# First version of a fused GNN-plus-expert-FFN kernel: split-precision aggregation, expert bucketing in DRAM, and a pipelined per-expert second phase

A Trainium2 kernel in raw Bass, reviewed for correctness before it was run.

## The reference

~~~python
import numpy as np
import jax
import jax.numpy as jnp
def _softmax(x, axis=-1):
    return jax.nn.softmax(x, axis=axis)
def _gelu(x):
    return jax.nn.gelu(x, approximate=True)
def _silu(x):
    return jax.nn.silu(x)
def _sigmoid(x):
    return jax.nn.sigmoid(x)
def _layernorm(x, axis=-1, eps=1e-05):
    m = jnp.mean(x, axis=axis, keepdims=True)
    v = jnp.var(x, axis=axis, keepdims=True)
    return (x - m) / jnp.sqrt(v + eps)
def _scatter_add(tgt, idx, src, axis=0):
    return tgt.at[idx].add(src)
def _segment_sum(src, seg, n):
    return jax.ops.segment_sum(src, seg, n)
kernel_name = 'mk_adj_ffn_d1_adj_r2_488191'
def setup_inputs(seed: int=0):
    np.random.seed(seed)
    _w = jnp.asarray
    def _rec_inputs():
        import jax
        import jax.numpy as jnp
        _gk = jax.random.key(seed)
        x = -0.0005207 + 1.001 * jax.random.normal(jax.random.fold_in(_gk, 1), (8192, 128), jnp.float32)
        _a = jax.random.bernoulli(jax.random.fold_in(_gk, 2), 0.000488281, (8192, 8192))
        _a = jnp.logical_or(_a, jnp.eye(8192, dtype=bool))
        _af = _a.astype(jnp.float32)
        _af = _af / jnp.maximum(_af.sum(-1, keepdims=True), 1.0)
        adj = _af
        return (x, adj)
    x, adj = _rec_inputs()
    def _L0_gnn_setup():
        import jax, jax.numpy as jnp
        import numpy as np
        N = 4096
        IN_DIM = 128
        OUT_DIM = 128
        key = jax.random.key(seed)
        k1, k2, k3 = jax.random.split(key, 3)
        features = jax.random.normal(k1, (N, IN_DIM), dtype=jnp.float32)
        A = jax.random.uniform(k2, (N, N), dtype=jnp.float32)
        A = A / jnp.sum(A, axis=-1, keepdims=True)
        weight = jax.random.normal(k3, (IN_DIM * 2, OUT_DIM), dtype=jnp.float32) * np.sqrt(6.0 / (IN_DIM * 2 + OUT_DIM))
        bias = jnp.zeros((OUT_DIM,), dtype=jnp.float32)
        return {'features': features, 'A': A, 'weight': weight, 'bias': bias}
    _L0_gnn_all = _L0_gnn_setup()
    _L0_gnn_in = {k: v for k, v in _L0_gnn_all.items() if k in ('weight', 'bias')}
    del _L0_gnn_all
    def _L0_ffn_setup():
        import jax, jax.numpy as jnp
        import numpy as np
        C = 128
        HID = 512
        E = 8
        TEMP = 1.0
        key = jax.random.key(seed)
        ks = jax.random.split(key, 7)
        x = jax.random.normal(ks[0], (8, 8192, C), dtype=jnp.float32)
        W1 = jax.random.normal(ks[1], (C, HID), dtype=jnp.float32) * 0.02
        b1 = jnp.zeros((HID,), dtype=jnp.float32)
        Wg = jax.random.normal(ks[2], (HID, E), dtype=jnp.float32) * 0.02
        bg = jnp.zeros((E,), dtype=jnp.float32)
        Wd = jax.random.normal(ks[3], (E, HID, C), dtype=jnp.float32) * 0.02
        bd = jnp.zeros((E, C), dtype=jnp.float32)
        return {'x': x, 'W1': W1, 'b1': b1, 'Wg': Wg, 'bg': bg, 'Wd': Wd, 'bd': bd}
    _L0_ffn_all = _L0_ffn_setup()
    _L0_ffn_in = {k: v for k, v in _L0_ffn_all.items() if k in ('W1', 'b1', 'Wg', 'bg', 'Wd', 'bd')}
    del _L0_ffn_all
    return {'x': x, 'adj': adj, 'L0_gnn_weight': _L0_gnn_in['weight'], 'L0_gnn_bias': _L0_gnn_in['bias'], 'L0_ffn_W1': _L0_ffn_in['W1'], 'L0_ffn_b1': _L0_ffn_in['b1'], 'L0_ffn_Wg': _L0_ffn_in['Wg'], 'L0_ffn_bg': _L0_ffn_in['bg'], 'L0_ffn_Wd': _L0_ffn_in['Wd'], 'L0_ffn_bd': _L0_ffn_in['bd']}
def reference(x, adj, L0_gnn_weight, L0_gnn_bias, L0_ffn_W1, L0_ffn_b1, L0_ffn_Wg, L0_ffn_bg, L0_ffn_Wd, L0_ffn_bd):
    import jax
    import jax.numpy as jnp
    def _L0_gnn_ref(features, A, weight, bias):
        import jax, jax.numpy as jnp
        import numpy as np
        N = 4096
        IN_DIM = 128
        OUT_DIM = 128
        agg_feats = jnp.matmul(A, features)
        cat_feats = jnp.concatenate([features, agg_feats], axis=-1)
        out = jnp.einsum('nd,df->nf', cat_feats, weight)
        return jax.nn.relu(out + bias)
    def _L0_ffn_ref(x, W1, b1, Wg, bg, Wd, bd):
        import jax, jax.numpy as jnp
        import numpy as np
        C = 128
        HID = 512
        E = 8
        TEMP = 1.0
        orig_shape = x.shape
        xf = x.reshape(-1, orig_shape[-1])
        H = jax.nn.gelu(xf @ W1 + b1, approximate=False)
        probs = jax.nn.softmax((H @ Wg + bg) / TEMP, axis=-1)
        assign = jnp.argmax(probs, axis=-1)
        out = jnp.zeros_like(xf)
        for e in range(Wd.shape[0]):
            y = H @ Wd[e] + bd[e]
            sel = (assign == e)[:, None]
            out = out + jnp.where(sel, probs[:, e:e + 1] * y, 0.0)
        return out.reshape(orig_shape)
    x = x + _L0_gnn_ref(_layernorm(x, axis=-1), adj, L0_gnn_weight, L0_gnn_bias)
    x = x + _L0_ffn_ref(_layernorm(x, axis=-1)[None], L0_ffn_W1, L0_ffn_b1, L0_ffn_Wg, L0_ffn_bg, L0_ffn_Wd, L0_ffn_bd)[0]
    return x
_drawn_inputs = setup_inputs
def setup_inputs(seed=0):
    import zlib
    import numpy as np
    out = dict(_drawn_inputs(seed))
    spreads = {'L0_gnn_bias': (0.0, 0.1),
     'L0_ffn_b1': (0.0, 0.8),
     'L0_ffn_bg': (0.0, 0.628),
     'L0_ffn_bd': (0.0, 0.8)}
    factors = {'L0_ffn_W1': 7.651, 'L0_ffn_Wg': 7.237, 'L0_ffn_Wd': 8.0}
    for name, (base, spread) in spreads.items():
        noise = np.random.default_rng([zlib.crc32(name.encode()), seed]).standard_normal(out[name].shape)
        drawn = base * np.exp(spread * noise) if base else spread * noise
        out[name] = jnp.asarray(drawn.astype(out[name].dtype))
    for name, factor in factors.items():
        out[name] = (out[name] * factor).astype(out[name].dtype)
    return out
~~~

## The kernel

A first version; none has passed the check yet.

The kernel runs both layers in one launch with hand-placed semaphores. Phase one normalises x, projects it, aggregates through the adjacency matrix with hi/lo float32r products, routes each token to its top expert and scatters the token rows into per-expert buckets in DRAM. Phase two walks 72 bucket tiles in 36 pairs, recomputes the hidden layer, applies only the chosen expert, and scatters finished rows to the output. Row loads, transposes, GELU, expert products and stores of successive pairs are overlapped through four row slots and two-deep work buffers.

~~~python
from contextlib import ExitStack
import concourse.bass as bass
from concourse import mybir
F32 = mybir.dt.float32
F32R = mybir.dt.float32r
BF16 = mybir.dt.bfloat16
I32 = mybir.dt.int32
U32 = mybir.dt.uint32
ALU = mybir.AluOpType
ACT = mybir.ActivationFunctionType
AX_X = mybir.AxisListType.X
P = 128
N = 8192
D = 128
HID = 512
E = 8
BT = 4
BN = BT * P
NB = N // BN
KH = HID // P
G = 4
NC = N // P // G
RAW = 4
HL = 2
XS = 4
REGION = N + P
ROW = D + 4
DUMMY = E * REGION
MAXT = N // P + E
assert MAXT % 8 == 0
PAIRS = MAXT // 2
EPS = 1e-5
QUAD = 4
C_ID, C_TRI, C_ONE = 0, P, 2 * P
C_IOTA = 3 * P
C_BASE = C_IOTA + E
C_HALF = C_BASE + E + 1
C_E = C_HALF + BT
C_P = C_E + BT * E
C_J = C_P + 1
C_LEN = C_J + MAXT
def kernel_body(nc, x, adj, w12, gnn_b, w1, b1, wg, bg, wd, bd, consts, tokens, out):
    with ExitStack() as ctx:
        def sb(name, shape, dt=F32, stack=ctx):
            return stack.enter_context(nc.sbuf_tensor(name, shape, dt))
        def sem(name):
            return ctx.enter_context(nc.semaphore(name))
        buckets = nc.dram_tensor("buckets", [DUMMY + P, ROW], F32, kind="Internal").ap()
        ps = ctx.enter_context(nc.psum_tensor("ps", [P, 8, 512], F32))
        AGG, TB, HB, GB, ZB = 0, 2, 3, 5, 6
        H2B, T2B, YB = 0, 4, 6
        cst = sb("cst", [P, C_LEN])
        tri = sb("tri", [P, P], BF16)
        ones = sb("ones", [P, P], BF16)
        w1h = sb("w1h", [P, HID], F32R)
        w1l = sb("w1l", [P, HID], F32R)
        b1c = sb("b1c", [P, KH])
        run = sb("run", [P, E + 1])
        ident = cst[:, C_ID:C_ID + P]
        one = ExitStack()
        raw = sb("raw", [P, RAW, G * BN], stack=one)
        zh = sb("zh", [P, N], F32R, one)
        zl = sb("zl", [P, N], F32R, one)
        hi = sb("hi", [P, HL, G * BN], F32R, one)
        lo = sb("lo", [P, HL, G * BN], F32R, one)
        u = sb("u", [P, N], F32, one)
        xg = sb("xg", [P, XS, BN], F32, one)
        hid = sb("hid", [P, KH, BN], F32, one)
        w1raw = hid[:, 0, :]
        turned = sb("turned", [P, BN], F32, one)
        pre = sb("pre", [P, BN], F32, one)
        xn = sb("xn", [P, BT, D], F32, one)
        xh = sb("xh", [P, BN], F32R, one)
        xl = sb("xl", [P, BN], F32R, one)
        rows = sb("rows", [P, 2, BT, ROW], F32, one)
        padrows = sb("padrows", [P, ROW], F32, one)
        w12s = sb("w12s", [P, 2 * D], F32, one)
        wgs = sb("wgs", [P, KH, E], F32, one)
        gbb = sb("gbb", [P, D], F32, one)
        bgb = sb("bgb", [P, E], F32, one)
        tok = sb("tok", [P, N // P], I32, one)
        st = sb("st", [P, BT, 6], F32, one)
        ms = sb("ms", [P, BT], F32, one)
        md = sb("md", [P, BT], F32, one)
        vs = sb("vs", [P, BT], F32, one)
        ve = sb("ve", [P, BT], F32, one)
        rs = sb("rs", [P, BT], F32, one)
        nm = sb("nm", [P, BT], F32, one)
        lg = sb("lg", [P, BT, E], F32, one)
        mx = sb("mx", [P, BT], F32, one)
        df = sb("df", [P, BT, E], F32, one)
        ex = sb("ex", [P, BT, E], F32, one)
        cand = sb("cand", [P, BT, E], F32, one)
        first = sb("first", [P, BT], F32, one)
        oh = sb("oh", [P, BT, E], BF16, one)
        sm = sb("sm", [P, BT], F32, one)
        place = sb("place", [P, BT, E], F32, one)
        slotf = sb("slotf", [P, BT], F32, one)
        slot = sb("slot", [P, 2, BT], U32, one)
        padslot = sb("padslot", [P, E + 1], U32, one)
        one.close()
        two = ctx
        wdraw = sb("wdraw", [P, KH * E * D], F32, two)
        rows2 = sb("rows2", [P, QUAD, 2, ROW], F32, two)
        tail0 = sb("tail0", [P, 2, 2 * D], F32, two)
        nt = sb("nt", [P, E], F32, two)
        cnt = sb("cnt", [P, E], I32, two)
        cnt2 = sb("cnt2", [P, E], I32, two)
        end = sb("end", [P, E], F32, two)
        past = sb("past", [P, MAXT, E], F32, two)
        pastn = sb("pastn", [P, MAXT, E], F32, two)
        ej = sb("ej", [P, MAXT], F32, two)
        sj = sb("sj", [P, MAXT], F32, two)
        used = sb("used", [P, MAXT], F32, two)
        rj = sb("rj", [P, MAXT], F32, two)
        tab = sb("tab", [P, 2, MAXT], I32, two)
        fill = sb("fill", [P, (RAW * G * BN - KH * E * D - QUAD * 2 * ROW - 4 * D - 4 * E
                               - 2 * MAXT * E - 6 * MAXT)], F32, two)
        wdh = sb("wdh", [P, KH, E * D], F32R, two)
        wdl = sb("wdl", [P, KH, E * D], F32R, two)
        bdb = sb("bdb", [P, E * D], F32, two)
        xh2 = sb("xh2", [P, 2, 2 * P], F32R, two)
        xl2 = sb("xl2", [P, 2, 2 * P], F32R, two)
        hid2 = sb("hid2", [P, KH, 2 * P], F32, two)
        hh = sb("hh", [P, 2, KH, 2 * P], F32R, two)
        hl = sb("hl", [P, 2, KH, 2 * P], F32R, two)
        y2 = sb("y2", [P, 2, D], F32, two)
        o2 = sb("o2", [P, 2, 2, D], F32, two)
        raw_in = [sem(f"raw_in{s}") for s in range(RAW)]
        xg_in = [sem(f"xg_in{s}") for s in range(XS)]
        cst_in, w_in = sem("cst_in"), sem("w_in")
        cast_done, w1h_done, w1l_done, pad_done = sem("cast_done"), sem("w1h_done"), sem("w1l_done"), sem("pad_done")
        hi_done, lo_done, chunk_done = sem("hi_done"), sem("lo_done"), sem("chunk_done")
        bn_done, parts_done, var_done = sem("bn_done"), sem("parts_done"), sem("var_done")
        ve_done, rs_done = sem("ve_done"), sem("rs_done")
        nm_done, xn_done, xnt_done = sem("nm_done"), sem("xn_done"), sem("xnt_done")
        turned_done, zu_done, zh_done, zl_done = sem("turned_done"), sem("zu_done"), sem("zh_done"), sem("zl_done")
        agt_done, ag_turned, pre_done, x2_done = sem("agt_done"), sem("ag_turned"), sem("pre_done"), sem("x2_done")
        xh_done, xl_done, h_done, gelu_done = sem("xh_done"), sem("xl_done"), sem("h_done"), sem("gelu_done")
        gate_done, lg_done, mx_done, df_done = sem("gate_done"), sem("lg_done"), sem("mx_done"), sem("df_done")
        ex_done, less_done, cand_done, first_done = sem("ex_done"), sem("less_done"), sem("cand_done"), sem("first_done")
        oh_done, sum_done, prob_done, count_done = sem("oh_done"), sem("sum_done"), sem("prob_done"), sem("count_done")
        at_done, pick_done, slotf_done, slot_done = sem("at_done"), sem("pick_done"), sem("slotf_done"), sem("slot_done")
        run_done, scattered = sem("run_done"), sem("scattered")
        padslot_done, padded, step_done, tab_done = sem("padslot_done"), sem("padded"), sem("step_done"), sem("tab_done")
        wd_in, bd_in, wdh_done, wdl_done = sem("wd_in"), sem("bd_in"), sem("wdh_done"), sem("wdl_done")
        rows_in = [sem(f"rows_in{s}") for s in range(QUAD)]
        n2_done, t2_done, xh2_done, xl2_done = sem("n2_done"), sem("t2_done"), sem("xh2_done"), sem("xl2_done")
        h2_done, gelu2_done, hh_done, hl_done = sem("h2_done"), sem("gelu2_done"), sem("hh_done"), sem("hl_done")
        y_done, yb_done = sem("y_done"), sem("yb_done")
        o_done = [sem(f"o_done{s}") for s in range(QUAD)]
        stored = [sem("stored0"), sem("stored1")]
        def ln_index(q):
            return q + NC
        block = ctx.enter_context(nc.Block())
        @block.sync
        def _(sp):
            def load_x(slot_, g, nth):
                sp.dma_start(xg[:, slot_, :], x[bass.ds(g * P, P), :]).then_inc(xg_in[slot_], 16)
            def load_chunk(b, c):
                if not (isinstance(b, int) and b == 0 and c < RAW):
                    sp.wait_ge(lo_done, b * NC + (c - RAW + 1))
                sp.dma_start(raw[:, c % RAW, :], adj[bass.ds((b * NC + c) * P, P), :]).then_inc(raw_in[c % RAW], 16)
            sp.dma_start(cst[:], consts).then_inc(cst_in, 16)
            for g in range(XS):
                load_x(g, g, 0)
            sp.dma_start(w12s[:], w12).then_inc(w_in, 16)
            sp.dma_start(gbb[:], gnn_b.partition_broadcast(P)).then_inc(w_in, 16)
            sp.dma_start(bgb[:], bg.partition_broadcast(P)).then_inc(w_in, 16)
            sp.dma_start(w1raw, w1).then_inc(w_in, 16)
            sp.dma_start(wgs[:].rearrange("p k e -> p (k e)"), wg).then_inc(w_in, 16)
            sp.dma_start(b1c[:], b1).then_inc(w_in, 16)
            sp.dma_start(tok[:], tokens).then_inc(w_in, 16)
            for c in range(NC):
                load_chunk(0, c)
                g = c + XS
                if g < NC:
                    sp.wait_ge(xn_done, g - XS + 1)
                    load_x(g % XS, g, g // XS)
            def block_loads(b, s):
                for c in range(NC):
                    load_chunk(b, c)
                    if c == 0:
                        if isinstance(b, int):
                            sp.wait_ge(xn_done, NC)
                            if b >= 3:
                                sp.wait_ge(x2_done, b - 2)
                        else:
                            sp.wait_ge(x2_done, b - 2)
                        load_x(s, b - 1, 0)
            block_loads(1, 0)
            block_loads(2, 1)
            with sp.Fori(1, NB // 2 - 1) as i:
                block_loads(i * 2 + 1, 0)
                block_loads(i * 2 + 2, 1)
            block_loads(NB - 1, 0)
            sp.wait_ge(x2_done, NB - 2)
            load_x(1, NB - 1, 0)
            sp.wait_ge(lo_done, NB * NC)
            sp.dma_start(wdraw[:], wd).then_inc(wd_in, 16)
            sp.wait_ge(chunk_done, NB * NC)
            sp.dma_start(bdb[:], bd.partition_broadcast(P)).then_inc(bd_in, 16)
            def load_rows(k, nth, i):
                for t in range(2):
                    r = sp.value_load(tab[0:1, 0, bass.ds(i * 2 + t, 1)], min_val=0, max_val=DUMMY)
                    sp.dma_start(rows2[:, k, t, :], buckets[bass.ds(r, P), :]).then_inc(rows_in[k], 16)
            sp.wait_ge(tab_done, 1)
            sp.wait_ge(scattered, 16 * BT * NB)
            sp.wait_ge(padded, 16 * (E + 1))
            for k in range(QUAD):
                load_rows(k, 0, k)
            with sp.Fori(1, PAIRS // QUAD) as i:
                for k in range(QUAD):
                    sp.wait_ge(stored[k % 2], i * (16 * QUAD) + 32 * (k // 2) + 32 - 16 * QUAD)
                    load_rows(k, 0, i * QUAD + k)
        @block.scalar
        def _(act):
            def split_hi(b, c):
                act.wait_ge(raw_in[c % RAW], (b * (NC // RAW) + c // RAW + 1) * 16)
                if not (isinstance(b, int) and b == 0 and c < HL):
                    act.wait_ge(chunk_done, b * NC + (c - HL + 1))
                act.copy(hi[:, c % HL, :], raw[:, c % RAW, :]).then_inc(hi_done, 1)
            act.wait_ge(w_in, 16 * 7)
            act.copy(w1h[:], w1raw).then_inc(w1h_done, 1)
            def turned_copy(g):
                act.wait_ge(xnt_done, g + 1)
                if g >= 1:
                    act.wait_ge(zu_done, g)
                act.copy(turned[:], ps[:, TB, :]).then_inc(turned_done, 1)
            def z_hi(g):
                act.wait_ge(zu_done, g + 1)
                act.copy(zh[:, g * BN:(g + 1) * BN].rearrange("p (t d) -> p t d", t=BT),
                         ps[:, ZB:ZB + 2, :].rearrange("p a (b d) -> p (a b) d", b=4)[:, 1::2, :]).then_inc(zh_done, 1)
            turned_copy(0)
            turned_copy(1)
            for c in range(NC):
                z_hi(c)
                if c + 2 < NC:
                    turned_copy(c + 2)
                split_hi(0, c)
            def aggregate_copy(q, s):
                act.wait_ge(chunk_done, q * NC + NC)
                act.copy(turned[:], ps[:, AGG + s, :]).then_inc(agt_done, 1)
            def ln_hi(q):
                act.wait_ge(xnt_done, ln_index(q) + 1)
                act.copy(xh[:], ps[:, TB, :]).then_inc(xh_done, 1)
            def gelu(q, h):
                act.wait_ge(h_done, q * KH + (h + 1))
                act.activation(hid[:, h, :], ps[:, HB + h % 2, :], ACT.Gelu, bias=b1c[:, h:h + 1]).then_inc(gelu_done, 1)
            def behind(q, s, c):
                if c == 1:
                    aggregate_copy(q, s)
                if c == 9:
                    ln_hi(q)
                if c == 12:
                    gelu(q, 0)
                    gelu(q, 1)
                if c == 14:
                    gelu(q, 2)
                    gelu(q, 3)
            def body(b, s):
                for c in range(NC):
                    behind(b - 1, 1 - s, c)
                    split_hi(b, c)
            body(1, 1)
            with act.Fori(1, NB // 2) as i:
                body(i * 2, 0)
                body(i * 2 + 1, 1)
            for c in range(NC):
                behind(NB - 1, (NB - 1) % 2, c)
            act.wait_ge(wd_in, 16)
            act.wait_ge(chunk_done, NB * NC)
            act.copy(wdh[:].rearrange("p k n -> p (k n)"), wdraw[:]).then_inc(wdh_done, 1)
            def ln_hi2(i, s):
                act.wait_ge(t2_done, i + 1)
                act.copy(xh2[:, s, :], ps[:, T2B + s, 0:2 * P]).then_inc(xh2_done, 1)
            def gelu2(i, s):
                act.wait_ge(h2_done, i + 1)
                if not (isinstance(i, int) and i == 0):
                    act.wait_ge(hl_done, i)
                for h in range(KH):
                    act.activation(hid2[:, h, :], ps[:, H2B + 2 * s + h // 2, (h % 2) * 2 * P:(h % 2 + 1) * 2 * P],
                                   ACT.Gelu, bias=b1c[:, h:h + 1]).then_inc(gelu2_done, 1)
                act.wait_ge(gelu2_done, i * KH + KH)
                if not (isinstance(i, int) and i < 2):
                    act.wait_ge(y_done, i - 1)
                act.copy(hh[:, s, :, :], hid2[:]).then_inc(hh_done, 1)
            ln_hi2(0, 0)
            ln_hi2(1, 1)
            gelu2(0, 0)
            ln_hi2(2, 0)
            gelu2(1, 1)
            ln_hi2(3, 1)
            with act.Fori(1, PAIRS // 2 - 1) as i:
                gelu2(i * 2, 0)
                ln_hi2(i * 2 + 2, 0)
                gelu2(i * 2 + 1, 1)
                ln_hi2(i * 2 + 3, 1)
            gelu2(PAIRS - 2, 0)
            gelu2(PAIRS - 1, 1)
        @block.vector
        def _(dve):
            dve.wait_ge(cst_in, 16)
            nc.vector.tensor_copy(tri[:], cst[:, C_TRI:C_TRI + P])
            nc.vector.tensor_copy(ones[:], cst[:, C_ONE:C_ONE + P])
            nc.vector.tensor_copy(run[:], cst[:, C_BASE:C_BASE + E + 1]).then_inc(cast_done, 1)
            def split_lo(b, c):
                dve.wait_ge(hi_done, b * NC + (c + 1))
                nc.vector.tensor_tensor(lo[:, c % HL, :], raw[:, c % RAW, :], hi[:, c % HL, :].bitcast(F32),
                                        ALU.subtract).then_inc(lo_done, 1)
            def ln_stats(n, tile):
                for t in range(BT):
                    last = nc.vector.bn_stats(st[:, t, :], tile(t))
                last.then_inc(bn_done, 1)
                dve.wait_ge(bn_done, n + 1)
                nc.vector.tensor_tensor(ms[:], st[:, :, 1], st[:, :, 4], ALU.add)
                nc.vector.tensor_tensor(md[:], st[:, :, 1], st[:, :, 4], ALU.subtract)
                nc.vector.tensor_tensor(vs[:], st[:, :, 2], st[:, :, 5], ALU.add).then_inc(parts_done, 1)
                dve.wait_ge(parts_done, n + 1)
                nc.vector.scalar_tensor_tensor(out=md[:], in0=md[:], scalar=0.25, in1=md[:],
                                               op0=ALU.mult, op1=ALU.mult)
                nc.vector.tensor_scalar(vs[:], vs[:], 1.0 / D, EPS, ALU.mult, ALU.add).then_inc(var_done, 1)
                dve.wait_ge(var_done, n + 1)
                nc.vector.tensor_tensor(ve[:], md[:], vs[:], ALU.add).then_inc(ve_done, 1)
            def ln_apply(n, tile):
                dve.wait_ge(rs_done, n + 1)
                nc.vector.scalar_tensor_tensor(out=nm[:], in0=ms[:], scalar=-0.5, in1=rs[:],
                                               op0=ALU.mult, op1=ALU.mult).then_inc(nm_done, 1)
                dve.wait_ge(nm_done, n + 1)
                if not (isinstance(n, int) and n == 0):
                    dve.wait_ge(xnt_done, n)
                for t in range(BT):
                    last = nc.vector.tensor_scalar(xn[:, t, :], tile(t), rs[:, t:t + 1], nm[:, t:t + 1],
                                                   ALU.mult, ALU.add)
                last.then_inc(xn_done, 1)
            def x_tile(g):
                return lambda t: xg[:, g % XS, t * D:(t + 1) * D]
            def start_stats(g):
                dve.wait_ge(xg_in[g % XS], 16 * (g // XS + 1))
                ln_stats(g, x_tile(g))
            def z_lo(g):
                dve.wait_ge(zh_done, g + 1)
                zu = ps[:, ZB:ZB + 2, :].rearrange("p a (b d) -> p (a b) d", b=4)
                nc.vector.tensor_tensor(u[:, g * BN:(g + 1) * BN].rearrange("p (t d) -> p t d", t=BT), zu[:, 0::2, :],
                                        gbb[:].unsqueeze(1).to_broadcast([P, BT, D]), ALU.add)
                sl = slice(g * BN, (g + 1) * BN)
                nc.vector.tensor_tensor(zl[:, sl].rearrange("p (t d) -> p t d", t=BT), zu[:, 1::2, :],
                                        zh[:, sl].bitcast(F32).rearrange("p (t d) -> p t d", t=BT),
                                        ALU.subtract).then_inc(zl_done, 1)
            dve.wait_ge(w1h_done, 1)
            nc.vector.tensor_tensor(w1l[:], w1raw, w1h[:].bitcast(F32), ALU.subtract).then_inc(w1l_done, 1)
            start_stats(0)
            ln_apply(0, x_tile(0))
            for g in range(1, 3):
                start_stats(g)
                ln_apply(g, x_tile(g))
            start_stats(3)
            for c in range(NC):
                z_lo(c)
                split_lo(0, c)
                if c + 3 < NC:
                    ln_apply(c + 3, x_tile(c + 3))
                if c + 4 < NC:
                    start_stats(c + 4)
            def residual(q, s):
                dve.wait_ge(ag_turned, q + 1)
                nc.vector.tensor_tensor(pre[:], ps[:, TB, :], u[:, bass.ds(q * BN, BN)], ALU.add).then_inc(pre_done, 1)
                if isinstance(q, int):
                    dve.wait_ge(xg_in[s], 16 * (NC // XS + q // 2 + 1))
                dve.wait_ge(pre_done, q + 1)
                if not (isinstance(q, int) and q < 2):
                    dve.wait_ge(scattered, (q - 1) * (16 * BT))
                nc.vector.scalar_tensor_tensor(out=rows[:, s, :, 0:D], in0=pre[:].rearrange("p (t d) -> p t d", t=BT),
                                               scalar=0.0, in1=xg[:, s, :].rearrange("p (t d) -> p t d", t=BT),
                                               op0=ALU.max, op1=ALU.add).then_inc(x2_done, 1)
            def x2_tile(s):
                return lambda t: rows[:, s, t, 0:D]
            def ln_lo(q, s):
                dve.wait_ge(xh_done, q + 1)
                nc.vector.tensor_tensor(xl[:], ps[:, TB, :], xh[:].bitcast(F32), ALU.subtract).then_inc(xl_done, 1)
            def row_scalars(q, s):
                nc.vector.tensor_copy(rows[:, s, :, D], rs[:])
                nc.vector.tensor_copy(rows[:, s, :, D + 1], nm[:])
            def behind(q, s, c, xcount):
                if c == 4:
                    dve.wait_ge(xg_in[s], xcount)
                    residual(q, s)
                if c == 5:
                    dve.wait_ge(x2_done, q + 1)
                    ln_stats(ln_index(q), x2_tile(s))
                if c == 7:
                    ln_apply(ln_index(q), x2_tile(s))
                    row_scalars(q, s)
                if c == 10:
                    ln_lo(q, s)
            def route(r, s, c):
                four = ps[:, GB, 0:BT * E].rearrange("p (t e) -> p t e", t=BT)
                iota = cst[:, C_IOTA:C_IOTA + E].unsqueeze(1).to_broadcast([P, BT, E])
                if c == 0:
                    dve.wait_ge(gate_done, r + 1)
                    nc.vector.tensor_tensor(lg[:], four, bgb[:].unsqueeze(1).to_broadcast([P, BT, E]),
                                            ALU.add).then_inc(lg_done, 1)
                if c == 1:
                    dve.wait_ge(lg_done, r + 1)
                    nc.vector.tensor_reduce(mx[:], lg[:], AX_X, ALU.max).then_inc(mx_done, 1)
                    dve.wait_ge(mx_done, r + 1)
                    nc.vector.tensor_tensor(df[:], lg[:], mx[:].unsqueeze(2).to_broadcast([P, BT, E]),
                                            ALU.subtract).then_inc(df_done, 1)
                if c == 2:
                    dve.wait_ge(df_done, r + 1)
                    nc.vector.tensor_scalar(cand[:], df[:], 0.0, float(E), ALU.is_lt, ALU.mult).then_inc(less_done, 1)
                    dve.wait_ge(less_done, r + 1)
                    nc.vector.tensor_tensor(cand[:], cand[:], iota, ALU.add).then_inc(cand_done, 1)
                    dve.wait_ge(cand_done, r + 1)
                    nc.vector.tensor_reduce(first[:], cand[:], AX_X, ALU.min).then_inc(first_done, 1)
                if c == 3:
                    dve.wait_ge(first_done, r + 1)
                    nc.vector.tensor_tensor(oh[:], iota, first[:].unsqueeze(2).to_broadcast([P, BT, E]),
                                            ALU.is_equal).then_inc(oh_done, 1)
                if c == 6:
                    dve.wait_ge(ex_done, r + 1)
                    nc.vector.tensor_reduce(sm[:], ex[:], AX_X, ALU.add).then_inc(sum_done, 1)
                    dve.wait_ge(sum_done, r + 1)
                    nc.vector.reciprocal(rows[:, s, :, D + 2], sm[:]).then_inc(prob_done, 1)
                if c == 8:
                    dve.wait_ge(count_done, r + 1)
                    nc.vector.tensor_tensor(place[:], four, run[:, 0:E].unsqueeze(1).to_broadcast([P, BT, E]),
                                            ALU.add).then_inc(at_done, 1)
                    nc.vector.tensor_copy(rows[:, s, :, D + 3].bitcast(I32), tok[:, bass.ds(r * BT, BT)])
                if c == 9:
                    dve.wait_ge(at_done, r + 1)
                    nc.vector.tensor_tensor(place[:], place[:], oh[:], ALU.mult).then_inc(pick_done, 1)
                    nc.vector.tensor_tensor(run[:, 0:E], run[:, 0:E], ps[:, GB, BT * E:(BT + 1) * E],
                                            ALU.add).then_inc(run_done, 1)
                    dve.wait_ge(pick_done, r + 1)
                    nc.vector.tensor_reduce(slotf[:], place[:], AX_X, ALU.add).then_inc(slotf_done, 1)
                    dve.wait_ge(slotf_done, r + 1)
                    nc.vector.tensor_copy(slot[:, s, :], slotf[:]).then_inc(slot_done, 1)
            def body(b, s, xcount, routed=True):
                for c in range(NC):
                    behind(b - 1, 1 - s, c, xcount)
                    if routed:
                        route(b - 2, s, c)
                    split_lo(b, c)
            starts = NC // XS
            body(1, 1, 16 * (starts + 1), routed=False)
            with dve.Fori(1, NB // 2) as i:
                body(i * 2, 0, (i + starts) * 16)
                body(i * 2 + 1, 1, (i + (starts + 1)) * 16)
            for c in range(NC):
                behind(NB - 1, 1, c, 16 * (starts + NB // 2))
                route(NB - 2, 0, c)
            for c in range(NC):
                route(NB - 1, 1, c)
            dve.wait_ge(run_done, NB)
            nc.vector.tensor_scalar(padslot[:], run[:], cst[:, C_P:C_P + 1], None, ALU.add).then_inc(padslot_done, 1)
            steps = [0]
            def then(ins):
                ins.then_inc(step_done, 1)
                steps[0] += 1
                dve.wait_ge(step_done, steps[0])
            dve.wait_ge(lo_done, NB * NC)
            then(nc.vector.tensor_tensor(nt[:], run[:, 0:E], cst[:, C_BASE:C_BASE + E], ALU.subtract))
            then(nc.vector.tensor_scalar(cnt[:], nt[:], float(P - 1), None, ALU.add))
            then(nc.vector.tensor_scalar(cnt2[:], cnt[:], 7, None, ALU.arith_shift_right))
            then(nc.vector.tensor_copy(nt[:], cnt2[:]))
            then(nc.vector.tensor_copy(end[:, 0:1], nt[:, 0:1]))
            for e in range(1, E):
                then(nc.vector.tensor_tensor(end[:, e:e + 1], end[:, e - 1:e], nt[:, e:e + 1], ALU.add))
            js = cst[:, C_J:C_J + MAXT]
            then(nc.vector.tensor_tensor(past[:], js.unsqueeze(2).to_broadcast([P, MAXT, E]),
                                         end[:].unsqueeze(1).to_broadcast([P, MAXT, E]), ALU.is_ge))
            nc.vector.tensor_reduce(ej[:], past[:], AX_X, ALU.add)
            then(nc.vector.tensor_tensor(pastn[:], past[:], nt[:].unsqueeze(1).to_broadcast([P, MAXT, E]), ALU.mult))
            then(nc.vector.tensor_reduce(sj[:], pastn[:], AX_X, ALU.add))
            nc.vector.tensor_scalar(used[:], ej[:], float(E), float(P), ALU.is_lt, ALU.mult)
            then(nc.vector.tensor_tensor(sj[:], js, sj[:], ALU.subtract))
            then(nc.vector.tensor_tensor(sj[:], sj[:], used[:], ALU.mult))
            then(nc.vector.scalar_tensor_tensor(out=rj[:], in0=ej[:], scalar=float(REGION), in1=sj[:],
                                                op0=ALU.mult, op1=ALU.add))
            nc.vector.tensor_copy(tab[:, 0, :], rj[:])
            then(nc.vector.tensor_scalar(ej[:], ej[:], float(E - 1), float(D), ALU.min, ALU.mult))
            nc.vector.tensor_copy(tab[:, 1, :], ej[:]).then_inc(tab_done, 1)
            dve.wait_ge(wdh_done, 1)
            nc.vector.tensor_tensor(wdl[:].rearrange("p k n -> p (k n)"), wdraw[:],
                                    wdh[:].bitcast(F32).rearrange("p k n -> p (k n)"), ALU.subtract).then_inc(wdl_done, 1)
            def normalise2(i, k, rcount):
                dve.wait_ge(rows_in[k], rcount)
                if not (isinstance(i, int) and i < 2):
                    dve.wait_ge(t2_done, i - 1)
                for t in range(2):
                    last = nc.vector.tensor_scalar(tail0[:, k % 2, t * D:(t + 1) * D], rows2[:, k, t, 0:D],
                                                   rows2[:, k, t, D:D + 1], rows2[:, k, t, D + 1:D + 2],
                                                   ALU.mult, ALU.add)
                last.then_inc(n2_done, 1)
            def ln_lo2(i, s):
                dve.wait_ge(xh2_done, i + 1)
                nc.vector.tensor_tensor(xl2[:, s, :], ps[:, T2B + s, 0:2 * P], xh2[:, s, :].bitcast(F32),
                                        ALU.subtract).then_inc(xl2_done, 1)
            def hidden_lo(i, s):
                dve.wait_ge(hh_done, i + 1)
                nc.vector.tensor_tensor(hl[:, s, :, :], hid2[:], hh[:, s, :, :].bitcast(F32),
                                        ALU.subtract).then_inc(hl_done, 1)
            def combine(i, k, ocount):
                s = k % 2
                dve.wait_ge(y_done, i + 1)
                for t in range(2):
                    e = dve.value_load(tab[0:1, 1, bass.ds(i * 2 + t, 1)], min_val=0, max_val=(E - 1) * D)
                    last = nc.vector.tensor_tensor(y2[:, t, :], ps[:, YB + s, t * D:(t + 1) * D],
                                                   bdb[:, bass.ds(e, D)], ALU.add)
                last.then_inc(yb_done, 1)
                dve.wait_ge(yb_done, i + 1)
                if ocount is not None:
                    dve.wait_ge(stored[s], ocount)
                for t in range(2):
                    last = nc.vector.scalar_tensor_tensor(out=o2[:, s, t, :], in0=y2[:, t, :],
                                                          scalar=rows2[:, k, t, D + 2:D + 3],
                                                          in1=rows2[:, k, t, 0:D], op0=ALU.mult, op1=ALU.add)
                last.then_inc(o_done[k], 1)
            dve.wait_ge(bd_in, 16)
            dve.wait_ge(tab_done, 1)
            normalise2(0, 0, 32)
            normalise2(1, 1, 32)
            ln_lo2(0, 0)
            normalise2(2, 2, 32)
            ln_lo2(1, 1)
            def steps2(i, r, k, n_ok=True, t_ok=True, o=True, ocount=None):
                hidden_lo(i, k % 2)
                if n_ok:
                    normalise2(i + 3, (k + 3) % QUAD, (r + (k + 3) // QUAD + 1) * 32)
                if t_ok:
                    ln_lo2(i + 2, k % 2)
                if o:
                    combine(i - 1, (k + 3) % QUAD, ocount)
            def o_count(r, k):
                return r * (32 * QUAD // 2) + 32 * ((k - 3) // 2 + 1)
            for k in range(QUAD):
                steps2(k, 0, k, o=k >= 1, ocount=o_count(0, k) if k >= 3 else None)
            with dve.Fori(1, PAIRS // QUAD - 1) as i:
                for k in range(QUAD):
                    steps2(i * QUAD + k, i, k, ocount=o_count(i, k))
            last_r = PAIRS // QUAD - 1
            for k in range(QUAD):
                i = last_r * QUAD + k
                steps2(i, last_r, k, n_ok=i + 3 < PAIRS, t_ok=i + 2 < PAIRS, ocount=o_count(last_r, k))
            combine(PAIRS - 1, QUAD - 1, o_count(last_r, QUAD))
        @block.gpsimd
        def _(pool):
            def rstd(n):
                pool.wait_ge(ve_done, n + 1)
                nc.gpsimd.tensor_tensor(rs[:], ve[:], cst[:, C_HALF:C_HALF + BT], ALU.pow).then_inc(rs_done, 1)
            def exps(r):
                pool.wait_ge(df_done, r + 1)
                nc.gpsimd.tensor_tensor(ex[:].rearrange("p t e -> p (t e)"), cst[:, C_E:C_E + BT * E],
                                        df[:].rearrange("p t e -> p (t e)"), ALU.pow).then_inc(ex_done, 1)
            def scatter(r, s):
                pool.wait_ge(cst_in, 16)
                pool.wait_ge(slot_done, r + 1)
                pool.wait_ge(prob_done, r + 1)
                for t in range(BT):
                    nc.gpsimd.indirect_dma_start(
                        out=buckets, out_offset=bass.IndirectOffsetOnAxis(ap=slot[:, s, t:t + 1], axis=0),
                        in_=rows[:, s, t, :], in_offset=None).then_inc(scattered, 16)
            nc.gpsimd.memset(padrows[:, 0:D + 3], 0.0)
            nc.gpsimd.memset(padrows[:, D + 3:ROW].bitcast(I32), N).then_inc(pad_done, 1)
            pool.wait_ge(cst_in, 16)
            for g in range(NC):
                rstd(g)
            rstd(ln_index(0))
            with pool.Fori(1, NB // 2) as i:
                for s in range(2):
                    r = i * 2 + (s - 2)
                    exps(r)
                    rstd(ln_index(r + 1))
                    scatter(r, s)
            exps(NB - 2)
            rstd(ln_index(NB - 1))
            scatter(NB - 2, 0)
            exps(NB - 1)
            scatter(NB - 1, 1)
            pool.wait_ge(padslot_done, 1)
            pool.wait_ge(pad_done, 1)
            for e in range(E + 1):
                nc.gpsimd.indirect_dma_start(
                    out=buckets, out_offset=bass.IndirectOffsetOnAxis(ap=padslot[:, e:e + 1], axis=0),
                    in_=padrows[:], in_offset=None).then_inc(padded, 16)
            def store(r, k):
                pool.wait_ge(padslot_done, 1)
                pool.wait_ge(o_done[k], r)
                for t in range(2):
                    nc.gpsimd.indirect_dma_start(
                        out=out, out_offset=bass.IndirectOffsetOnAxis(
                            ap=rows2[:, k, t, D + 3:D + 4].bitcast(U32), axis=0),
                        in_=o2[:, k % 2, t, :], in_offset=None,
                        bounds_check=N - 1, oob_is_err=False).then_inc(stored[k % 2], 16)
            with pool.Fori(1, PAIRS // QUAD + 1) as i:
                for k in range(QUAD):
                    store(i, k)
            pool.wait_ge(stored[0], 16 * PAIRS)
            pool.wait_ge(stored[1], 16 * PAIRS)
        @block.tensor
        def _(pe):
            def split_product(dst, ah, al, bh, bl, start, stop):
                nc.tensor.matmul(dst, ah, bh, start=start, stop=False)
                nc.tensor.matmul(dst, ah, bl, start=False, stop=False)
                return nc.tensor.matmul(dst, al, bh, start=False, stop=stop)
            def chunk(b, s, c):
                pe.wait_ge(lo_done, b * NC + (c + 1))
                for g in range(G):
                    k = c * G + g
                    zs, ns = slice(k * P, (k + 1) * P), slice(g * BN, (g + 1) * BN)
                    last = split_product(ps[:, AGG + s, :], zh[:, zs], zl[:, zs], hi[:, c % HL, ns], lo[:, c % HL, ns],
                                         start=(k == 0), stop=(k == G * NC - 1))
                last.then_inc(chunk_done, 1)
            def turn_norm(n):
                pe.wait_ge(xn_done, n + 1)
                for t in range(BT):
                    last = nc.tensor.transpose(ps[:, TB, t * P:(t + 1) * P], xn[:, t, :], ident)
                last.then_inc(xnt_done, 1)
            def z_and_u(g):
                pe.wait_ge(turned_done, g + 1)
                if g >= 1:
                    pe.wait_ge(zl_done, g)
                for t in range(BT):
                    last = nc.tensor.matmul(ps[:, ZB + t // 2, (t % 2) * 2 * D:(t % 2 + 1) * 2 * D],
                                            turned[:, t * P:(t + 1) * P], w12s[:], start=True, stop=True)
                last.then_inc(zu_done, 1)
            pe.wait_ge(cst_in, 16)
            pe.wait_ge(w_in, 16 * 7)
            turn_norm(0)
            pe.wait_ge(turned_done, 1)
            z_and_u(0)
            turn_norm(1)
            for c in range(NC):
                if c + 2 < NC:
                    pe.wait_ge(turned_done, c + 2)
                    turn_norm(c + 2)
                if c + 1 < NC:
                    z_and_u(c + 1)
                pe.wait_ge(zl_done, c + 1)
                chunk(0, 0, c)
            def behind(q, s, c):
                if c == 2:
                    pe.wait_ge(agt_done, q + 1)
                    for t in range(BT):
                        last = nc.tensor.transpose(ps[:, TB, t * P:(t + 1) * P], turned[:, t * P:(t + 1) * P], ident)
                    last.then_inc(ag_turned, 1)
                if c == 7:
                    turn_norm(ln_index(q))
                if c in (10, 12):
                    for h in range(c - 10, c - 8):
                        pe.wait_ge(xl_done, q + 1)
                        if c == 12:
                            pe.wait_ge(gelu_done, q * KH + (h - 1))
                        hs = slice(h * P, (h + 1) * P)
                        split_product(ps[:, HB + h % 2, :], w1h[:, hs], w1l[:, hs], xh[:], xl[:],
                                      start=True, stop=True).then_inc(h_done, 1)
                if c == 14:
                    pe.wait_ge(gelu_done, q * KH + KH)
                    for t in range(BT):
                        for h in range(KH):
                            last = nc.tensor.matmul(ps[:, GB, t * E:(t + 1) * E], hid[:, h, t * P:(t + 1) * P],
                                                    wgs[:, h, :], start=(h == 0), stop=(h == KH - 1))
                    last.then_inc(gate_done, 1)
            def count(r, c):
                if c == 5:
                    pe.wait_ge(oh_done, r + 1)
                    flat = oh[:].rearrange("p t e -> p (t e)")
                    nc.tensor.matmul(ps[:, GB, 0:BT * E], tri[:], flat, start=True, stop=False, skip_group_check=True)
                    for t in range(1, BT):
                        nc.tensor.matmul(ps[:, GB, t * E:BT * E], ones[:], flat[:, 0:(BT - t) * E],
                                         start=False, stop=False, skip_group_check=True)
                    for t in range(BT):
                        last = nc.tensor.matmul(ps[:, GB, BT * E:(BT + 1) * E], ones[:], oh[:, t, :],
                                                start=False, stop=(t == BT - 1), skip_group_check=True)
                    last.then_inc(count_done, 1)
            def body(b, s, counted=True):
                for c in range(NC):
                    behind(b - 1, 1 - s, c)
                    if counted:
                        count(b - 2, c)
                    chunk(b, s, c)
            pe.wait_ge(w1l_done, 1)
            body(1, 1, counted=False)
            with pe.Fori(1, NB // 2) as i:
                body(i * 2, 0)
                body(i * 2 + 1, 1)
            for c in range(NC):
                behind(NB - 1, 1, c)
                count(NB - 2, c)
            for c in range(NC):
                count(NB - 1, c)
            def turn2(i, s):
                pe.wait_ge(n2_done, i + 1)
                for t in range(2):
                    last = nc.tensor.transpose(ps[:, T2B + s, t * P:(t + 1) * P], tail0[:, s, t * D:(t + 1) * D], ident)
                last.then_inc(t2_done, 1)
            def hidden2(i, s):
                pe.wait_ge(xl2_done, i + 1)
                if not (isinstance(i, int) and i < 2):
                    pe.wait_ge(gelu2_done, i * KH - KH)
                for h in range(KH):
                    hs = slice(h * P, (h + 1) * P)
                    last = split_product(ps[:, H2B + 2 * s + h // 2, (h % 2) * 2 * P:(h % 2 + 1) * 2 * P],
                                         w1h[:, hs], w1l[:, hs], xh2[:, s, :], xl2[:, s, :], start=True, stop=True)
                last.then_inc(h2_done, 1)
            def expert(i, s):
                pe.wait_ge(hl_done, i + 1)
                if not (isinstance(i, int) and i < 2):
                    pe.wait_ge(yb_done, i - 1)
                for t in range(2):
                    e = pe.value_load(tab[0:1, 1, bass.ds(i * 2 + t, 1)], min_val=0, max_val=(E - 1) * D)
                    for k in range(KH):
                        ts = slice(t * P, (t + 1) * P)
                        last = split_product(ps[:, YB + s, t * D:(t + 1) * D], hh[:, s, k, ts], hl[:, s, k, ts],
                                             wdh[:, k, bass.ds(e, D)], wdl[:, k, bass.ds(e, D)],
                                             start=(k == 0), stop=(k == KH - 1))
                last.then_inc(y_done, 1)
            pe.wait_ge(gelu_done, NB * KH)
            pe.wait_ge(run_done, NB)
            pe.wait_ge(wdl_done, 1)
            pe.wait_ge(tab_done, 1)
            turn2(0, 0)
            turn2(1, 1)
            hidden2(0, 0)
            pe.wait_ge(xl2_done, 1)
            turn2(2, 0)
            hidden2(1, 1)
            def steps2(i, s, first_=False, t_ok=True, h_ok=True):
                if t_ok:
                    pe.wait_ge(xl2_done, i + 2)
                    turn2(i + 3, 1 - s)
                if h_ok:
                    hidden2(i + 2, s)
                expert(i, s)
            steps2(0, 0)
            steps2(1, 1)
            with pe.Fori(1, PAIRS // 2 - 2) as i:
                steps2(i * 2, 0)
                steps2(i * 2 + 1, 1)
            for i in range(PAIRS - 4, PAIRS):
                steps2(i, i % 2, t_ok=i + 3 < PAIRS, h_ok=i + 2 < PAIRS)
def _constants():
    import numpy as np
    c = np.zeros((P, C_LEN), np.float32)
    c[:, C_ID:C_ID + P] = np.eye(P)
    c[:, C_TRI:C_TRI + P] = np.triu(np.ones((P, P)), 1)
    c[:, C_ONE:C_ONE + P] = 1
    c[:, C_IOTA:C_IOTA + E] = np.arange(E)
    c[:, C_BASE:C_BASE + E + 1] = np.arange(E + 1) * REGION
    c[:, C_HALF:C_HALF + BT] = -0.5
    c[:, C_E:C_E + BT * E] = np.e
    c[:, C_P] = np.arange(P)
    c[:, C_J:C_J + MAXT] = np.arange(MAXT)
    tokens = np.arange(N, dtype=np.int32).reshape(N // P, P).T.copy()
    return c, tokens
def kernel(**inputs):
    import numpy as np
    import concourse.bacc as bacc
    from concourse.bass_utils import run_bass_kernel_spmd
    a = {k: np.asarray(v) for k, v in inputs.items()}
    consts, tokens = _constants()
    arrays = {
        "adj": a["adj"].reshape(NB, BN, NC, G, P).transpose(0, 2, 4, 3, 1).reshape(NB * NC * P, G * BN),
        "x": a["x"].reshape(NB, BT, P, D).transpose(0, 2, 1, 3).reshape(NB * P, BT * D),
        "w12": a["L0_gnn_weight"].reshape(2, D, D).transpose(1, 0, 2).reshape(D, 2 * D),
        "gnn_b": a["L0_gnn_bias"],
        "w1": a["L0_ffn_W1"],
        "b1": a["L0_ffn_b1"].reshape(KH, P).T,
        "wg": a["L0_ffn_Wg"].reshape(KH, P, E).transpose(1, 0, 2).reshape(P, KH * E),
        "bg": a["L0_ffn_bg"],
        "wd": a["L0_ffn_Wd"].reshape(E, KH, P, D).transpose(2, 1, 0, 3).reshape(P, KH * E * D),
        "bd": a["L0_ffn_bd"].reshape(E * D),
        "consts": consts,
        "tokens": tokens,
    }
    arrays = {k: np.ascontiguousarray(v) for k, v in arrays.items()}
    nc = bacc.Bacc("TRN2", target_bir_lowering=False, num_devices=1)
    args = [nc.dram_tensor(f"in_{k}", v.shape, mybir.dt.from_np(v.dtype), kind="ExternalInput").ap()
            for k, v in arrays.items()]
    order = ["x", "adj", "w12", "gnn_b", "w1", "b1", "wg", "bg", "wd", "bd", "consts", "tokens"]
    by = dict(zip(arrays, args))
    out = nc.dram_tensor("out", (N, D), F32, kind="ExternalOutput").ap()
    kernel_body(nc, *[by[k] for k in order], out)
    r = run_bass_kernel_spmd(nc, [{f"in_{k}": v for k, v in arrays.items()}], core_ids=[0])
    return r.results[0]["out"]
~~~

## The check

The check is the build for the chip, then a run in the instruction-level simulator with its race detector on. The run must end, and the outputs must be finite and agree with the reference within bounds. The ways it can end:

A. it passes
B. a data race: two accesses to the same memory (SBUF, PSUM or DRAM) that nothing orders, a PSUM bank conflict among them
C. a semaphore race: a wait that different increments can meet, or an increment or clear that is not ordered with a wait and can change what the wait sees
D. deadlock or hang: instructions wait on each other for ever, whether the build finds the cycle, the simulator stops, or the run times out
E. NaN or inf turns up in an output or on the way
F. wrong values: finite, but they differ from the reference by more than the check allows
G. a read of memory that was never written or still holds another tile's data, or an access out of bounds
H. the build refuses the kernel: no space, an operand or instruction that the hardware rules do not allow, or a check of the builder such as low-precision accumulation
I. the chip stops the program with an error

## The review, before the run

**SBUF.** Phase one needs about 205 KB per partition, under the roughly 208 KiB usable. The phase-two tensors reuse those addresses. `wdraw` through `fill` total exactly the 8192 floats of `raw`, `wdh` and `wdl` fill `zh`, and the rest (31744 bytes) fits in `zl`. The writers wait for `lo_done` or `chunk_done` at `NB * NC`, so the overlay is ordered.

**PSUM, phase one.**
- AGG: PE waits for `agt_done` at c == 2, a block before it rewrites that bank.
- TB: rewritten only after `turned_done`, or `xl_done` from the previous block, and at c == 7 after `xn_done`.
- HB: guarded by `gelu_done`.
- GB: the gate at c == 14 follows the `xl_done` wait, and DVE signals `xl_done` after its c == 8 and c == 9 reads.
- The count group opens with one `start=True`. The Trainium skill (PSUM page) says that clears the written bits of the whole bank, so columns 32 to 39 overwrite first and then add. Safe.

**PSUM, phase two.** T2B waits for `xl2_done`, H2B for `gelu2_done` at (i-1)*4, and YB for `yb_done`. All three cover pair i-2.

**Phase-one counts.**
- `raw_in`, `xg_in` (80 for q = 0 and 1, 96 for q = 2, 192 for q = 15) and `lo_done` match on every trip.
- `scattered` at `(q - 1) * 64` covers scatters through q-2, and scatter q-1 cannot yet have been issued.
- The startup interleave of `turned_copy`, `z_hi`, `z_lo` and `turn_norm` advances when followed group by group.

**Routing.** The prefix counts, base offsets, pad rows and dummy tile are exact integers below 2^24. Every bucket row that is loaded has been written. Token index 8192 is dropped by `bounds_check`.

**Numerics.** The combination of the bn_stats halves, the hi/lo split and the first-maximum choice all agree with the reference.

**`stored` sharing.** Two row slots share each `stored` semaphore. `combine` waits for the store of pair p-2 before it releases pair p, so only one pair is in flight per semaphore. `o_count` gives 32, 32, 64, 64, 96 for pairs 2 to 6, as required.

**Row slots, phase two: the least trusted place.** `rows2` has `QUAD` = 4 slots. A slot is held from load until store, because `combine` reads the residual and probability from it and the store reads the token index from it. Each DVE step runs in this order:

`hidden_lo(i, k % 2)`, then `normalise2(i + 3, (k + 3) % QUAD, ...)`, then `ln_lo2`, then `combine(i - 1, (k + 3) % QUAD, ocount)`.

The pair normalised and the pair combined are i+3 and i-1, four apart, so they occupy the same slot, and the newer pair comes first.

With i = 1, k = 1, r = 0:
- DVE enters `normalise2(4, 0, 64)` and waits for `rows_in[0]` >= 64. The initial load gave 32.
- The next 32 come from SP's loop at i = 1, k = 0, behind `stored[0]` >= 64 + 0 + 32 - 64 = 32.
- `stored[0]` first rises in Pool's `store(1, 0)`, which waits for `o_done[0]` >= 1.
- `o_done[0]` first rises in `combine(0, 0)`, which is later in the same DVE step.

The cycle is DVE → SP → Pool → DVE, and nothing else increments any of these semaphores. PE has finished `expert(0, 0)`, so `combine` has its product. PE then stops in `turn2(4, 0)` on `n2_done` >= 5, and ACT stops in `ln_hi2(4, 0)` on `t2_done` >= 5. This does not depend on data or timing. The Trainium skill (Debugging Trainium Hangs) names an unsatisfiable set of semaphore waits as a kernel-level cause of hangs.

Calling `combine` before `normalise2` would break the cycle. `combine(0)` needs only `y_done` >= 1, and PE reaches that with pairs 0 to 3 normalised.

**Residual risk before that point.** The builder could refuse something, such as pow on Pool, symbolic waits or dynamic float32r slices. The race detector could object to same-engine ordering or to the indirect scatters. No line supports either.

Chances: A 2%, B 4%, C 2%, D 84%, E 1%, F 2%, G 1%, H 3%, I 1%.

Forecast: D.

## The result

The version deadlocked.

~~~text
DeadlockException: Deadlock detected!
simulate(): machine quiescent with 10 timeline(s) still parked — deadlock:
  core 0 I-1393: parked on SemWait { wait: SyncWait { sync_type: semaphore, id: 168, ant_name: Some("t2_done"), wait_mode: sem_ge_reg, wait_value: None, wait_reg: Some("Activation_tmp_1390") }, receive_overhead_ns: 8 }
  core 0 I-1395: parked on DeviceAcquire { device: Engine { engine: Activation, component: WAIT_STAGE }, role: OTHER, parts: DeviceParts { mask: 65535, mode: 0 } }
  core 0 I-2408: parked on SemWait { wait: SyncWait { sync_type: semaphore, id: 163, ant_name: Some("rows_in0"), wait_mode: sem_ge_imm, wait_value: Some(64), wait_reg: None }, receive_overhead_ns: 11 }
  core 0 I-3129: parked on SemWait { wait: SyncWait { sync_type: semaphore, id: 177, ant_name: Some("o_done0"), wait_mode: sem_ge_reg, wait_value: None, wait_reg: Some("Pool_Pool___fori_3121_i_snap_3124") }, receive_overhead_ns: 8 }
  core 0 I-4685: parked on DeviceAcquire { device: Engine { engine: PE, component: WAIT_STAGE }, role: OTHER, parts: DeviceParts { mask: 65535, mode: 0 } }
  core 0 I-4685: parked on SemWait { wait: SyncWait { sync_type: semaphore, id: 167, ant_name: Some("n2_done"), wait_mode: sem_ge_imm, wait_value: Some(5), wait_reg: None }, receive_overhead_ns: 29 }
  core 0 I-4686: parked on DeviceAcquire { device: Engine { engine: PE, component: WAIT_STAGE }, role: OTHER, parts: DeviceParts { mask: 65535, mode: 0 } }
  core 0 I-4688: parked on DeviceAcquire { device: Engine { engine: PE, component: WAIT_STAGE }, role: OTHER, parts: DeviceParts { mask: 65535, mode: 0 } }
  core 0 I-5622: parked on SemWait { wait: SyncWait { sync_type: semaphore, id: 181, ant_name: Some("stored0"), wait_mode: sem_ge_reg, wait_value: None, wait_reg: Some("SP_tmp_710") }, receive_overhead_ns: 0 }
  Core 0: DVE waits for SP, SP waits for PL, PL waits for DVE.
  The program has branches, so an instruction said to be still to come may never run.
  Core 0: DVE is stuck at I-2408 (EventSemaphore, just before kernel.py:492): rows_in0 (Sem163) is 32 and must be >= 64. SP I-734 (DMACopy, kernel.py:206) would add 16, but comes 5 instructions after I-5622, where SP is stuck; 1 more instruction would add to it.
  Core 0: SP is stuck at I-5622 (FusedRegOps, just before kernel.py:205): stored0 (Sem181) is 0 and must be >= 32. PL I-3130 (DMACopy, kernel.py:591) would add 16, but comes 1 instruction after I-3129, where PL is stuck; 3 more instructions would add to it.
[cut]
~~~

## The repair

A later version passed the same check. Against the failing version:

~~~diff
--- before.py
+++ after.py
@@ -27,10 +27,10 @@
 ROW = D + 4
 DUMMY = E * REGION
 MAXT = N // P + E
-assert MAXT % 8 == 0
+assert MAXT % 12 == 0
 PAIRS = MAXT // 2
 EPS = 1e-5
-QUAD = 4
+RING = 6
 C_ID, C_TRI, C_ONE = 0, P, 2 * P
 C_IOTA = 3 * P
 C_BASE = C_IOTA + E
@@ -101,7 +101,7 @@
         one.close()
         two = ctx
         wdraw = sb("wdraw", [P, KH * E * D], F32, two)
-        rows2 = sb("rows2", [P, QUAD, 2, ROW], F32, two)
+        rows2 = sb("rows2", [P, RING, 2, ROW], F32, two)
         tail0 = sb("tail0", [P, 2, 2 * D], F32, two)
         nt = sb("nt", [P, E], F32, two)
         cnt = sb("cnt", [P, E], I32, two)
@@ -114,7 +114,7 @@
         used = sb("used", [P, MAXT], F32, two)
         rj = sb("rj", [P, MAXT], F32, two)
         tab = sb("tab", [P, 2, MAXT], I32, two)
-        fill = sb("fill", [P, (RAW * G * BN - KH * E * D - QUAD * 2 * ROW - 4 * D - 4 * E
+        fill = sb("fill", [P, (RAW * G * BN - KH * E * D - RING * 2 * ROW - 4 * D - 4 * E
                                - 2 * MAXT * E - 6 * MAXT)], F32, two)
         wdh = sb("wdh", [P, KH, E * D], F32R, two)
         wdl = sb("wdl", [P, KH, E * D], F32R, two)
@@ -124,7 +124,7 @@
         hid2 = sb("hid2", [P, KH, 2 * P], F32, two)
         hh = sb("hh", [P, 2, KH, 2 * P], F32R, two)
         hl = sb("hl", [P, 2, KH, 2 * P], F32R, two)
-        y2 = sb("y2", [P, 2, D], F32, two)
+        y2 = sb("y2", [P, 2, 2, D], F32, two)
         o2 = sb("o2", [P, 2, 2, D], F32, two)
         raw_in = [sem(f"raw_in{s}") for s in range(RAW)]
         xg_in = [sem(f"xg_in{s}") for s in range(XS)]
@@ -144,11 +144,11 @@
         run_done, scattered = sem("run_done"), sem("scattered")
         padslot_done, padded, step_done, tab_done = sem("padslot_done"), sem("padded"), sem("step_done"), sem("tab_done")
         wd_in, bd_in, wdh_done, wdl_done = sem("wd_in"), sem("bd_in"), sem("wdh_done"), sem("wdl_done")
-        rows_in = [sem(f"rows_in{s}") for s in range(QUAD)]
+        rows_in = [sem(f"rows_in{s}") for s in range(RING)]
         n2_done, t2_done, xh2_done, xl2_done = sem("n2_done"), sem("t2_done"), sem("xh2_done"), sem("xl2_done")
         h2_done, gelu2_done, hh_done, hl_done = sem("h2_done"), sem("gelu2_done"), sem("hh_done"), sem("hl_done")
         y_done, yb_done = sem("y_done"), sem("yb_done")
-        o_done = [sem(f"o_done{s}") for s in range(QUAD)]
+        o_done = [sem(f"o_done{s}") for s in range(RING)]
         stored = [sem("stored0"), sem("stored1")]
         def ln_index(q):
             return q + NC
@@ -207,12 +207,12 @@
             sp.wait_ge(tab_done, 1)
             sp.wait_ge(scattered, 16 * BT * NB)
             sp.wait_ge(padded, 16 * (E + 1))
-            for k in range(QUAD):
+            for k in range(RING):
                 load_rows(k, 0, k)
-            with sp.Fori(1, PAIRS // QUAD) as i:
-                for k in range(QUAD):
-                    sp.wait_ge(stored[k % 2], i * (16 * QUAD) + 32 * (k // 2) + 32 - 16 * QUAD)
-                    load_rows(k, 0, i * QUAD + k)
+            with sp.Fori(1, PAIRS // RING) as i:
+                for k in range(RING):
+                    sp.wait_ge(stored[k % 2], i * (16 * RING) + 32 * (k // 2) + 32 - 16 * RING)
+                    load_rows(k, 0, i * RING + k)
         @block.scalar
         def _(act):
             def split_hi(b, c):
@@ -506,14 +506,14 @@
                 dve.wait_ge(y_done, i + 1)
                 for t in range(2):
                     e = dve.value_load(tab[0:1, 1, bass.ds(i * 2 + t, 1)], min_val=0, max_val=(E - 1) * D)
-                    last = nc.vector.tensor_tensor(y2[:, t, :], ps[:, YB + s, t * D:(t + 1) * D],
+                    last = nc.vector.tensor_tensor(y2[:, s, t, :], ps[:, YB + s, t * D:(t + 1) * D],
                                                    bdb[:, bass.ds(e, D)], ALU.add)
                 last.then_inc(yb_done, 1)
                 dve.wait_ge(yb_done, i + 1)
                 if ocount is not None:
                     dve.wait_ge(stored[s], ocount)
                 for t in range(2):
-                    last = nc.vector.scalar_tensor_tensor(out=o2[:, s, t, :], in0=y2[:, t, :],
+                    last = nc.vector.scalar_tensor_tensor(out=o2[:, s, t, :], in0=y2[:, s, t, :],
                                                           scalar=rows2[:, k, t, D + 2:D + 3],
                                                           in1=rows2[:, k, t, 0:D], op0=ALU.mult, op1=ALU.add)
                 last.then_inc(o_done[k], 1)
@@ -527,23 +527,23 @@
             def steps2(i, r, k, n_ok=True, t_ok=True, o=True, ocount=None):
                 hidden_lo(i, k % 2)
                 if n_ok:
-                    normalise2(i + 3, (k + 3) % QUAD, (r + (k + 3) // QUAD + 1) * 32)
+                    normalise2(i + 3, (k + 3) % RING, (r + (k + 3) // RING + 1) * 32)
                 if t_ok:
                     ln_lo2(i + 2, k % 2)
                 if o:
-                    combine(i - 1, (k + 3) % QUAD, ocount)
+                    combine(i - 1, (k - 1) % RING, ocount)
             def o_count(r, k):
-                return r * (32 * QUAD // 2) + 32 * ((k - 3) // 2 + 1)
-            for k in range(QUAD):
+                return r * (32 * RING // 2) + 32 * ((k - 3) // 2 + 1)
+            for k in range(RING):
                 steps2(k, 0, k, o=k >= 1, ocount=o_count(0, k) if k >= 3 else None)
-            with dve.Fori(1, PAIRS // QUAD - 1) as i:
-                for k in range(QUAD):
-                    steps2(i * QUAD + k, i, k, ocount=o_count(i, k))
-            last_r = PAIRS // QUAD - 1
-            for k in range(QUAD):
-                i = last_r * QUAD + k
+            with dve.Fori(1, PAIRS // RING - 1) as i:
+                for k in range(RING):
+                    steps2(i * RING + k, i, k, ocount=o_count(i, k))
+            last_r = PAIRS // RING - 1
+            for k in range(RING):
+                i = last_r * RING + k
                 steps2(i, last_r, k, n_ok=i + 3 < PAIRS, t_ok=i + 2 < PAIRS, ocount=o_count(last_r, k))
-            combine(PAIRS - 1, QUAD - 1, o_count(last_r, QUAD))
+            combine(PAIRS - 1, RING - 1, o_count(last_r, RING))
         @block.gpsimd
         def _(pool):
             def rstd(n):
@@ -593,8 +593,8 @@
                             ap=rows2[:, k, t, D + 3:D + 4].bitcast(U32), axis=0),
                         in_=o2[:, k % 2, t, :], in_offset=None,
                         bounds_check=N - 1, oob_is_err=False).then_inc(stored[k % 2], 16)
-            with pool.Fori(1, PAIRS // QUAD + 1) as i:
-                for k in range(QUAD):
+            with pool.Fori(1, PAIRS // RING + 1) as i:
+                for k in range(RING):
                     store(i, k)
             pool.wait_ge(stored[0], 16 * PAIRS)
             pool.wait_ge(stored[1], 16 * PAIRS)
~~~

## Why

Phase two keeps each pair of bucket tiles in one of `QUAD` = 4 slots of `rows2`. A slot stays occupied until its store has finished. `combine` reads the residual and the probability from it, and the store takes its token index from `rows2[:, k, t, D + 3:D + 4]`.

One DVE step in `steps2` runs in this order:

1. `hidden_lo(i, k % 2)`
2. `normalise2(i + 3, (k + 3) % QUAD, ...)`
3. `ln_lo2(i + 2, k % 2)`
4. `combine(i - 1, (k + 3) % QUAD, ocount)`

Pairs i+3 and i-1 are four apart, so they share a slot. The new pair is demanded before the old one is released.

The first such step is i = 1, k = 1, r = 0.

- **DVE, the waiter, earlier in code order.** `normalise2(4, 0, 64)` waits for `rows_in[0]`. The initial load of pair 0 gave two increments of 16. The tool agrees: "rows_in0 (Sem163) is 32 and must be >= 64".
- **SP.** The two missing increments come from `load_rows` at i = 1, k = 0 of its loop. That load sits behind a wait for 64 + 0 + 32 - 64 = 32 on `stored[0]`. The tool reports "stored0 (Sem181) is 0 and must be >= 32".
- **Pool.** `stored[0]` first rises in `store(1, 0)`, behind `pool.wait_ge(o_done[k], r)`, that is `o_done[0]` >= 1. The tool lists Pool on `o_done0`.
- **DVE, the holder, later in code order.** `o_done[0]` first rises in `combine(0, 0)`, two calls after the parked wait in the same step.

DVE is in order, so it never reaches that call. DVE's part is the unrolled Python loop `for k in range(QUAD)`, and SP and Pool are each in the first trip of a loop with fixed bounds, so the tool's caveat about branches leaves no other path. The result is "DVE waits for SP, SP waits for PL, PL waits for DVE".

PE on `n2_done` >= 5 is `turn2(4, 0)`, and ACT on `t2_done` is `ln_hi2(4, 0)`. Both are downstream of the stall.

The repair replaces the four slots by `RING = 6`. Now `normalise2(i + 3)` needs the store of pair i-3, whose `combine` ran in step i-2. The first reuse is `normalise2(6, 0, 64)` in step 3. SP's load of pair 6 waits for 1*96 + 0 + 32 - 96 = 32 on `stored[0]`, which pair 0 supplies after `combine(0, 0)` in step 1. Each of DVE's waits for a refilled slot therefore depends on a `combine` in an earlier DVE step. This cures the cycle and keeps the call order unchanged.

Several edits follow from the new size:

- `rows2`, `rows_in`, `o_done`, the loop bounds and the counts scale with it.
- The slot expression in `combine` becomes `(k - 1) % RING`, because `(k + 3)` names the same slot as `(k - 1)` modulo 4 but not modulo 6.
- The 36 pairs must divide by 6, hence `MAXT % 12`.
- The deeper ring costs 528 floats per partition, and `fill` shrinks from 912 to 384.

The extra dimension on `y2` has no part in the deadlock, since no semaphore in the cycle depends on it. It separates the write of one pair's `y2` from the previous pair's reads. Whether a single `y2` would have failed with six slots is not settled, since no run tried it.

A smaller change that breaks the cycle is to call `combine` before `normalise2` with four slots (not run). By the counts, the one thing `combine(0, 0)` waits for from another engine is `y_done` >= 1, which PE reaches with pairs 0 to 3 normalised. It would put the store and reload of a slot directly on DVE's path.

## On a chip

The same semaphore values would never be reached on a chip, so the engines would hang and the run would end in a timeout instead of a result. This rests on the code's own counts and on the Trainium skill's page Debugging Trainium Hangs, which lists an unsatisfiable set of semaphore waits as a cause of kernel hangs; no chip run is shown.

## The review in hindsight

The review was right, in both letter and place. The deciding step was comparing pair numbers within one DVE step: "The pair normalised and the pair combined are i+3 and i-1, four apart, so they occupy the same slot, and the newer pair comes first." It then put numbers on the whole ring: `rows_in[0]` at 32 against 64, `stored[0]` needing 32, and `o_done[0]` needing 1. The tool printed the first two values and listed Pool waiting on `o_done0`.

It also placed the side stalls correctly, PE in `turn2(4, 0)` and ACT in `ln_hi2(4, 0)`. It checked that PE had already finished `expert(0, 0)`, which rules out a missing product as the reason for the stall.

Its suggested cure, `combine` before `normalise2`, differs from the repair that passed. It was not run, but the counts support it. No real flaw appears in the reasoning that led to the forecast.

## What to carry to other kernels

When a pipeline prefetches into a ring of slots, subtract the oldest pair still held from the newest pair demanded within one step of one engine. If the difference equals or exceeds the ring depth and the same engine makes both the demand and the release, the release of the pair whose slot is demanded must come before the demand in that engine's code, or the ring must be deeper or the prefetch shorter. Follow the refill through every engine it crosses (load, store, release) and check that the last link lies earlier in the waiter's own program than the wait. When the depth changes, redo every count and slot expression that relied on the old modulus.
